# A change to a kernel

A Trainium2 kernel in raw Bass. Each change is traced through the code before it is run; then its result is given, and at the end why.

## The inputs

From the reference program:

~~~python
kernel_name = 'mk_gnn_resnorm_d2_gnn_r8_118ed0'
~~~

The reference program's inputs, by name, type and shape:

~~~text
x: float32 [6250, 256]
src: int32 [106250]
dst: int32 [106250]
edge_weight: float32 [106250]
edge_weight_n2: float32 [106250]
L0_gnn_gamma: float32 [256]
L0_gnn_beta: float32 [256]
L0_gnn_W_in: float32 [256, 256]
L0_gnn_b_in: float32 [256]
L0_gnn_W_out: float32 [256, 256]
L0_gnn_b_out: float32 [256]
L0_gnn_W_x2i: float32 [512, 512]
L0_gnn_b_x2i: float32 [512]
L0_gnn_W_h2h: float32 [256, 512]
L1_gnn_weight: float32 [256, 256]
L1_gnn_bias: float32 [256]
~~~

## The kernel

This version passes the check below. Parts that the changes do not touch are left out, as marked.

~~~python
import concourse.bass as bass
import concourse.mybir as mybir
from contextlib import ExitStack
P = 128
N, D, E = 6250, 256, 106250
NT = -(-N // P)
NTP = NT + 1
FULL = N // P
TAIL = N - FULL * P
CPG = 4
GE = CPG * P
NG = -(-(E // GE + NT) // 8) * 8
NG_PLAIN = -(-(-(-E // GE)) // 8) * 8
NC = NG * CPG
NM = NG_PLAIN * CPG
# ... lines 16 to 20 left out
MW = 260
MROWS = NG * GE
# ... lines 23 to 26 left out
RING = 4
# ... lines 28 to 30 left out
PARTS = E // GE + NT
# ... lines 32 to 34 left out
FIRST_END = E // GE
# ... lines 36 to 43 left out
    def __init__(self, engine, semaphore, base=0):
        self.engine, self.semaphore, self.base, self.n = engine, semaphore, base, 0
# ... lines 46 to 49 left out
def need(engine, semaphore, value):
    if not isinstance(value, int) or value > 0:
        engine.wait_ge(semaphore, value)
def is_tile(t):
    return not isinstance(t, int) or 0 <= t < NT
def over_tiles(engine, step, after=0, lag=1, turn=2):
# ... lines 56 to 58 left out
    with engine.Fori(peeled, FULL // turn) as i:
# ... lines 60 to 63 left out
def gnn_program(nc, x, src, dst, edge_weight, edge_weight_n2, gamma, beta, w_in, b_in, w_out, b_out,
                w_x2i, b_x2i, w_h2h, w_l1, b_l1, out):
    ctx = ExitStack()
    with ctx:
# ... lines 68 to 75 left out
        S = Semaphores()
# ... lines 77 to 79 left out
        records = dram("records", [NG * GE, 4])
# ... lines 81 to 86 left out
        arena = sb("arena", [P, COLUMNS_W + X_AT + 4160])
        columns, work = arena[:, 0:COLUMNS_W], arena[:, COLUMNS_W:COLUMNS_W + X_AT + 4160]
        def area(at, shape, dt=F32):
            n = 1
            for d in shape:
                n *= d
            v = work[:, at:at + n]
            if len(shape) == 2:
                v = v.rearrange("p (a b) -> p a b", b=shape[1])
            elif len(shape) == 3:
                v = v.rearrange("p (a b c) -> p a b c", b=shape[1], c=shape[2])
            return v if dt == F32 else v.bitcast(dt)
# ... lines 99 to 113 left out
        raw_si, raw_di = area(0, [NC], I32), area(NC, [NC], I32)
        raw_place = slot_f
        raw = [area(2 * NC, [NC]), half_unit, area(X_AT - 2 * NC, [NC]), area(X_AT - NC, [NC])]
# ... lines 117 to 131 left out
        ident, ones, upper = sb("ident", [P, P]), sb("ones", [P, P]), sb("upper", [P, P])
        iota = sb("iota", [P, P])
# ... lines 134 to 139 left out
        pcol = sb("pcol", [P, 1])
# ... lines 141 to 148 left out
        part_wins = sb("part_wins", [1, PARTS // 4], I32)
        two_dests = sb("two_dests", [1, NU // 2], I32)
        dlow, dhigh = sb("dlow", [P, 2]), sb("dhigh", [P, 2])
        dlowi, dwini = sb("dlowi", [P, 2], I32), sb("dwini", [P, 2], I32)
        wide, widest = sb("wide", [P, 2]), sb("widest", [P, 1])
        flag = sb("flag", [1, 1], I32)
        low_tab = sb("low_tab", [1, NG], I32)
        low_two = sb("low_two", [1, NG // 2], I32)
        four_wins = sb("four_wins", [1, NU // 4], I32)
        wins_f = part_c(11)[0:1, 0:NU // 4]
        parts_f = part_c(11)[0:1, 2 * P:2 * P + PARTS // 4]
        pair_row = sb("pair_row", [1, NU // 2], I32)
        zeros = sb("zeros", [P, 1, MW])
        stage = sb("stage", [P, RING, CPG], I32)
        bn6, mv, rstd = sb("bn6", [P, 2, 6]), sb("mv", [P, 4, 2]), sb("rstd", [P, 4, 1])
        mv_all, rstd_all = kept[:, 0:2 * NT].rearrange("p (t k) -> p t k", k=2), kept[:, 2 * NT:3 * NT]
        big = area(0, [RING, CPG, MW])
# ... lines 166 to 173 stand in the diff
        pair = area(hot_at + 2048, [RING, 4, MW])
        gates_in = columns[:, 8 * D:8 * D + GATES * 4 * D].rearrange("p (k n) -> p k n", k=GATES)
        ub, gb = area(2048, [2, 2 * D]), area(3072, [2, 2 * D])
        st = area(hot_at, [2, 4, P])
        node_rows = area(hot_at + 2048, [2, D])
        result = wx[:, :, :].rearrange("p k (u d) -> p (k u) d", d=D)
        xn, hn = area(hot_at + 1024, [2, D]), area(hot_at + 1536, [2, D])
        shifted = area(hot_at + 1024, [2, 2 * D])
        mean_t = area(hot_at + 2048, [2, P])
        turned = area(hot_at + 1024, [4, 2, P])
        last_hot = [hot[:, k, :, :] for k in range(2)] + [area(hot_at + 2304 + k * GE, [CPG, P]) for k in range(LAST_HOTS - 2)]
        last_rows = arena[:, BACK_W:BACK_W + LAST_ROWS * CPG * D].rearrange("p (k c) -> p k c", k=LAST_ROWS)
        assert LAST_ROWS & LAST_ROWS - 1 == 0 and BACK_W <= 4 * D + NC and BACK_W + LAST_ROWS * CPG * D <= COLUMNS_W + 2048
        assert PARTS % (4 * RING) == 0 and PARTS <= NG
        slot_row = low_tab[0:1, 0:PARTS]
        parts_i, parts_n = (area(hot_at + 4928 + k * PARTS, [PARTS])[0:1, :] for k in range(2))
        xs, xt = area(X_AT, [RING, 2 * D]), area(X_AT + 3904, [D])
        shift_t, bio_t, w_t = area(X_AT + 2048, [2, P]), area(X_AT + 2304, [4, P]), area(X_AT + 2880, [8, P])
        const_row = xs[0:1, 2:4, :]
        in_sums = node_a[:, :, :].rearrange("p t d -> p (t d)").rearrange("p (k n) -> p k n", k=2)
        low_tiles = NTP // 2
        in_w_row = flat_c[0:1, low_tiles * MW:low_tiles * MW + NTP * P]
        in_w = sb("in_w", [P, NT])
        neg_mean = in_w
# ... lines 198 to 203 stand in the diff
            return ctx.enter_context(nc.psum_tensor(name, [P, n * 2 * D], F32))
        banks23, banks67 = bank("ps23", 2), bank("ps67", 2)
        ps = [bank("ps0"), bank("ps1")] + [banks23[:, k * 2 * D:(k + 1) * 2 * D] for k in range(2)] + [bank("ps4"), bank("ps5")]
        ps += [banks67[:, k * 2 * D:(k + 1) * 2 * D] for k in range(2)]
        unit, picked = banks23[:, 0:NM], banks67[:, 0:NM]
        numbers_in, numbers_out = banks67[:, NM:NM + P], ps[6][:, D + P:2 * D]
        def tile_of(table, t, d=D):
            return table[:, bass.ds(t, 1), 0:d].rearrange("p o d -> p (o d)")
        def row_view(v):
            return v.rearrange("(o n) -> o n", o=1)
        edges = ((src, raw_si, "ends_loaded"), (dst, raw_di, "ends_loaded"),
                 (edge_weight, raw[2], "weight_loaded"), (edge_weight_n2, raw[3], "weight_loaded"))
        PLAIN, ALL = NG_PLAIN // RING, NG // RING
        PAIRS = NU // 2
        def pairs_of(g):
            done = [(n * PAIRS + RING * (PLAIN - FIRST) - 1) // (RING * (PLAIN - FIRST)) for n in (g - RING * FIRST, g + 1 - RING * FIRST)]
            return list(range(max(done[0], 0), min(done[1], PAIRS)))
# ... lines 221 to 254 left out
        def _(sp):
            sp.wait_ge(S["pads_set"], 1)
            full2 = (E - P * GE) // GE
            even = full2 // 16 * 16
            for a, to, loaded in edges:
                v = to.rearrange("p (h q) -> p h q", h=2)
                rows = a[0:(P + full2) * GE].rearrange("(g q) -> g q", q=GE)
# ... lines 262 to 265 left out
            with sp.If(general):
                sp.wait_ge(S["re_empty"], 1)
                for g in range(NG // 16):
                    sp.dma_start(records[g * 16 * GE:(g + 1) * 16 * GE, :].rearrange("(p q) k -> p (q k)", p=P),
                                 rec[:, 0:16 * GE // P, :].rearrange("p q k -> p (q k)")).then_inc(S["re_cleared"], 16)
                sp.wait_ge(S["re_put"], 16 * NC)
                rv = records.rearrange("(h g q) k -> h g (q k)", h=2, q=GE)
# ... lines 273 to 292 left out
            sp.dma_start(const_rows.rearrange("(o k) n -> o (k n)", o=1), const_row.rearrange("p k n -> p (k n)")).then_inc(S["const_moved"], 16)
            sp.wait_ge(S["const_moved"], 16)
            def out_loads(g, s):
                need(sp, S["out_mm"], g - RING + 1)
                r = nc.sync.value_load(low_tab[0:1, bass.ds(g, 1)]).with_bounds(min_val=0, max_val=N - P)
                sp.dma_start(tab[:, s, :], x[bass.ds(r, P), :]).then_inc(S[f"out_load{s}"], 16)
            def out_turn(i, first=False):
                for s in range(RING):
                    out_loads(RING * i + s, s)
                    if first and s == 1:
                        sp.wait_ge(S["prep_mm"], 4)
                        sp.dma_start(cx, x[0:P, :]).then_inc(S["cx_loaded"], 16)
                        sp.wait_ge(S["slots_ready"], 1)
                        sp.dma_start(in_w_row.rearrange("p (k d) -> p k d", d=D),
                                     zeros[0:1, :, 0:D].broadcast_to([1, NTP * P // D, D])).then_inc(S["row_cleared"], 16)
                    if s == (3 if first else 2) and is_tile(i):
                        sp.wait_ge(S["c_h"], i + 1)
                        sp.wait_ge(S["c_turned"], i + 1)
                        if isinstance(i, int) and i + 1 == FULL:
                            sp.dma_start(cx[0:TAIL, :], x[FULL * P:N, :]).then_inc(S["cx_loaded"], 16)
                        elif is_tile(i + 1):
                            sp.dma_start(cx, x[bass.ds((i + 1) * P, P), :]).then_inc(S["cx_loaded"], 16)
                    if s == 3 and is_tile(i):
                        sp.wait_ge(S["c_sum"], i + 1)
                        sp.dma_start(gate_rows[bass.ds(i * P, P), :], cg).then_inc(S["c_stored"], 16)
            out_turn(0, first=True)
            for i in range(1, FULL - 1):
                out_turn(i)
            for i in range(FULL - 1, PLAIN):
                out_turn(i)
            with sp.If(general):
                with sp.Fori(PLAIN, ALL) as i:
                    for s in range(RING):
                        out_loads(RING * i + s, s)
            for k in range(RING):
                sp.wait_ge(S[f"sent{k}"], 16 * CPG * PLAIN)
            with sp.If(general):
                for k in range(RING):
                    sp.wait_ge(S[f"sent{k}"], 16 * CPG * ALL)
            def back_load(q, k):
                need(sp, S["back_mm"], 2 * (q - RING + 1))
                need(sp, S["back_kept"], 2 * (q - RING + 1))
                units = units_of(nc.sync, q)
# ... lines 336 to 341 stand in the diff
                for k in range(RING):
                    back_load(RING * i + k, k)
            def gates_load(t, s):
                need(sp, S["gate_sums"], t - GATES + 1)
                need(sp, S["xn_made"], t - GATES + 1)
                sp.dma_start(gates_in[:, s, 0:3 * D], gate_rows[bass.ds(t * P, P), :]).then_inc(S[f"gates_load{s}"], 16)
                if isinstance(t, int) and t == FULL:
                    sp.dma_start(gates_in[0:TAIL, s, 3 * D:4 * D], x[FULL * P:N, :]).then_inc(S[f"gates_load{s}"], 16)
                else:
                    sp.dma_start(gates_in[:, s, 3 * D:4 * D], x[bass.ds(t * P, P), :]).then_inc(S[f"gates_load{s}"], 16)
            sp.wait_ge(S["w_turned"], 1)
            sp.dma_start(w1[:, :, :], w_l1.rearrange("(k p) n -> p k n", p=P)).then_inc(S["weights"], 16)
            sp.dma_start(b1_b[:, :], row_view(b_l1).broadcast_to([P, D])).then_inc(S["weights"], 16)
            sp.wait_ge(S["c_stored"], 16 * NT)
            sp.wait_ge(S["sums_done"], 1)
            sp.dma_start(const_b.rearrange("p k n -> p (k n)"),
                         const_rows.rearrange("(o k) n -> o (k n)", o=1).broadcast_to([P, 4 * D])).then_inc(S["const_moved"], 16)
# ... lines 359 to 364 left out
            with sp.Fori(3, SPANS) as i:
# ... lines 366 to 383 left out
        def _(pool):
            link = Chain(pool, S["constants"])
            nc.gpsimd.memset(ones[:, :], 1.0)
            link(nc.gpsimd.memset(ident[:, :], 0.0))
            link(nc.gpsimd.affine_select(out=ident[:, :], in_=ident[:, :], compare_op=ALU.not_equal, fill=1.0,
# ... lines 389 to 393 left out
            nc.gpsimd.iota(iota[:, :], [[1, P]], base=0, channel_multiplier=0, allow_small_or_imprecise_dtypes=True)
            nc.gpsimd.iota(iota_u, [[UR, NU]], base=0, channel_multiplier=0, allow_small_or_imprecise_dtypes=True)
            nc.gpsimd.iota(pcol[:, :], [[0, 1]], base=0, channel_multiplier=1, allow_small_or_imprecise_dtypes=True)
            nc.gpsimd.iota(iota_w[:, :], [[1, NTP]], base=0, channel_multiplier=0,
# ... lines 398 to 400 left out
            with pool.If(general):
                pool.wait_ge(S["re_cleared"], 16 * (NG // 16))
                with pool.Fori(0, NC // RING) as i:
                    pool.wait_ge(S["re_staged"], i + 1)
                    pool.sem_inc(S["may"], 1)
                    for j in range(RING):
                        nc.gpsimd.indirect_dma_start(
                            out=records, out_offset=bass.IndirectOffsetOnAxis(ap=stage[:, j, 0:1], axis=0),
                            in_=rec_put[:, j, :], in_offset=None, bounds_check=NG * GE - 1, oob_is_err=False).then_inc(S["re_put"], 16)
            def gather(s, ids):
                for j in range(CPG):
                    nc.gpsimd.indirect_dma_start(
                        out=big[:, s, j, 0:D], out_offset=None, in_=x,
                        in_offset=bass.IndirectOffsetOnAxis(ap=ids[:, j:j + 1], axis=0)).then_inc(S[f"in_rows{s}"], 16)
            def scatter(s, ids):
                for j in range(CPG):
                    nc.gpsimd.indirect_dma_start(
                        out=messages, out_offset=bass.IndirectOffsetOnAxis(ap=ids[:, j:j + 1], axis=0),
                        in_=big[:, s, j, :], in_offset=None).then_inc(S[f"sent{s}"], 16)
# ... lines 420 to 431 left out
            with pool.If(general):
                with pool.Fori(PLAIN, ALL) as i:
# ... lines 434 to 438 left out
                for k in range(RING):
                    pool.wait_ge(S[f"sent{k}"], 16 * CPG * ALL)
            for g in range(RING * FIRST, NG_PLAIN):
                if g < RING * (FIRST + 1):
                    pool.wait_ge(S[f"sent{g % RING}"], 16 * CPG * PLAIN)
# ... lines 444 to 446 left out
            with pool.If(general):
                with pool.Fori(PLAIN, ALL) as i:
                    for s in range(RING):
                        pool.wait_ge(S["in_staged"], RING * (i - PLAIN) + s + 1)
# ... lines 451 to 480 left out
        def _(act):
            full2 = (E - P * GE) // GE
            rest = E - (P + full2) * GE
            act.wait_ge(S["pads_set"], 1)
            even = full2 // 16 * 16
            for a, to, loaded in edges:
                v = to.rearrange("p (h q) -> p h q", h=2)
                act.dma_start(v[even:full2, 1, :],
                              a[(P + even) * GE:(P + full2) * GE].rearrange("(g q) -> g q", q=GE)).then_inc(S[loaded], 16)
                act.dma_start(v[full2:full2 + 1, 1, 0:rest],
                              a[(P + full2) * GE:E].rearrange("(g q) -> g q", g=1)).then_inc(S[loaded], 16)
            act.wait_ge(S["constants"], 5)
            nc.scalar.activation(node_a[:, CLEARED:NTP, :], zeros[:, :, 0:D].broadcast_to([P, NTP - CLEARED, D]),
                                 ACT.Copy).then_inc(S["sums_cleared"], 1)
            act.wait_ge(S["weight_loaded"], 16 * 8)
            for d, s in ((wio[:, :, 0:D], w_in.rearrange("(k p) n -> p k n", p=P)),
# ... lines 497 to 499 left out
                         (gamma_b[:, :], row_view(gamma).broadcast_to([P, D])),
                         (beta_b[:, :], row_view(beta).broadcast_to([P, D])),
                         (bio_b[:, 0:D], row_view(b_in).broadcast_to([P, D])),
                         (bio_b[:, D:2 * D], row_view(b_out).broadcast_to([P, D])),
                         (bx_b, row_view(b_x2i).broadcast_to([P, 2 * D]))):
# ... lines 505 to 511 left out
            def in_scale(i, s):
                act.wait_ge(S[f"in_rows{s}"], (i + 1) * 16 * CPG)
                for j in range(CPG):
                    last = nc.scalar.activation(big[:, s, j, 0:D], big[:, s, j, 0:D], ACT.Copy,
# ... lines 516 to 520 left out
            for n in range(4):
                act.wait_ge(S["weights_turned"], n + 1)
                to = carried[:, n % 2 * NC // 2:(n % 2 + 1) * NC // 2, 1 - n // 2]
                nc.scalar.activation(to.rearrange("p (g j) -> p g j", j=CPG), ps[4 + n % 2][:, :].rearrange("p (j g) -> p g j", j=CPG),
                                     ACT.Copy).then_inc(S["weights_copied"], 1)
# ... lines 526 to 528 left out
            nc.scalar.activation(ident_lines, ident[:, :], ACT.Copy)
            nc.scalar.activation(place_lines, raw_place, ACT.Copy).then_inc(S["weights_copied"], 1)
# ... lines 531 to 542 left out
            def weights_turned():
                act.wait_ge(S["prep_mm"], 1)
                nc.scalar.activation(w_t[:, 0:4, :], ps[3][:, :].rearrange("p (k n) -> p k n", k=4), ACT.Copy)
                nc.scalar.activation(w_t[:, 4:8, :], ps[0][:, :].rearrange("p (k n) -> p k n", k=4), ACT.Copy).then_inc(S["prep_out"], 1)
            def biases_turned():
                act.wait_ge(S["prep_mm"], 2)
                nc.scalar.activation(bio_t, ps[1][:, :].rearrange("p (k n) -> p k n", k=4), ACT.Copy).then_inc(S["prep_out"], 1)
            def constants():
                act.wait_ge(S["prep_mm"], 3)
                act.wait_ge(S["x_sq_used"], XPAIRS + 1)
                for k in range(2):
                    last = nc.scalar.activation(const_row[:, k, :], ps[2 * k][0:1, :], ACT.Copy)
# ... lines 555 to 559 left out
                        step()
            for i in range(PREP + 5, FIRST - 1):
                scale_turn(i)
            for s in range(RING - 1):
                in_scale(FIRST - 1, s)
            def out_messages(i, s):
                g = RING * i + s
                act.wait_ge(S["out_mm"], g + 1)
                need(act, S[f"sent{s}"], i * 16 * CPG)
                for j in range(CPG):
                    b = ps[2 * (s % 2) + j // 2]
                    last = nc.scalar.activation(big[:, s, j, 0:D], b[:, (j % 2) * D:(j % 2 + 1) * D], ACT.Copy,
                                                scale=carried[:, bass.ds(g * CPG + j, 1), 0])
                last.then_inc(S["out_msg"], 1)
            def out_turn(i, tiles, first=False):
                for s in range(RING):
                    if not (first and s < 2):
                        out_messages(i, s)
# ... lines 578 to 584 stand in the diff
            out_turn(0, True, first=True)
            for i in range(1, NT):
                out_turn(i, True)
            for i in range(NT, PLAIN):
                out_turn(i, False)
            with act.If(general):
                with act.Fori(PLAIN, ALL) as i:
                    out_turn(i, False)
            def keep(q, k):
                v = nc.scalar.value_load(two_dests[0:1, bass.ds(q, 1)]).with_bounds(min_val=0, max_val=(CPG // 2 * PARTS - 1) * (1 + (1 << UNIT_BITS)))
                to = [(v & ((1 << UNIT_BITS) - 1)).with_bounds(min_val=0, max_val=CPG // 2 * PARTS - 1),
                      (v >> UNIT_BITS).with_bounds(min_val=0, max_val=CPG // 2 * PARTS - 1)]
                units = units_of(nc.scalar, q)
                act.wait_ge(S["back_rel"], q + 1)
                for u in range(2):
                    need(act, S["back_kept"], 2 * q + u)
                    nc.scalar.activation(back_ids[:, bass.ds(units[u], 1), :].rearrange("p o j -> p (o j)"),
                                         pair[:, k, 2 * u:2 * u + 2, D + 3], ACT.Copy)
                    nc.scalar.activation(back_units[:, bass.ds(to[u], 1), :, :].rearrange("p o j k -> p (o j) k"),
                                         pair[:, k, 2 * u:2 * u + 2, D + 1:D + 3], ACT.Copy).then_inc(S["back_kept"], 1)
# ... lines 605 to 608 left out
            nc.scalar.activation(columns[:, 0:BACK_W].rearrange("p (a b) -> p a b", b=D),
                                 zeros[:, :, 0:D].broadcast_to([P, BACK_W // D, D]), ACT.Copy).then_inc(S["back_cleared"], 1)
# ... lines 611 to 615 left out
            with act.If(general):
                with act.Fori(PLAIN, ALL) as i:
# ... lines 618 to 620 left out
            def gates_step(t, s):
                r = 1 - s
                if is_tile(t):
                    need(act, S["e_turned"], t - 1)
                    act.sem_inc(S["may"], 1)
                    nc.scalar.activation(node_rows[:, s, :], tile_of(node_c, t), ACT.Copy).then_inc(S["e_rows"], 1)
                if is_tile(t - 1):
                    need(act, S["e_mm"], t - 2)
                    nc.scalar.activation(st[:, r, 0:2, :], in_sums[:, :, bass.ds((t - 1) * P, P)], ACT.Copy)
                    act.wait_ge(S["e_turned"], t)
                    nc.scalar.activation(st[:, r, 2:4, :], halves(ps[r][:, 0:D]), ACT.Copy).then_inc(S["e_out"], 1)
                if is_tile(t - 3):
# ... lines 633 to 637 left out
                    nc.scalar.activation(in_sums[:, :, bass.ds((t - 3) * P, P)], halves(zeros[:, 0, 0:D]), ACT.Copy).then_inc(S["in_cleared"], 1)
# ... lines 639 to 645 left out
            with act.Fori(2, SPANS) as i:
# ... lines 647 to 684 left out
            def turned_out(t):
# ... lines 686 to 688 left out
                nc.scalar.activation(turned[:, t % 4, :, :], halves(ps[4 + t % 2][:, 0:D]), ACT.Copy).then_inc(S["e_out"], 1)
# ... lines 690 to 704 left out
        def _(pe):
# ... lines 706 to 717 left out
            with pe.If(general):
                for n in range(8):
                    if n:
                        pe.wait_ge(S["re_copied"], n)
                    for j in range(CPG):
                        last = nc.tensor.transpose(ps[6][:, j * P:(j + 1) * P], by_chunk(raw[n // 2])[:, n % 2, j, :], ident[:, :])
# ... lines 724 to 726 left out
                for j in range(CPG):
                    last = nc.tensor.transpose(ps[6][:, j * P:(j + 1) * P], by_chunk(raw[0])[:, 1, j, :], ident[:, :])
                last.then_inc(S["re_turned"], 1)
            pe.wait_ge(S["edges_final"], 1)
            def turn(to, v, half, turned):
                for j in range(CPG):
                    last = nc.tensor.transpose(to[:, j * P:(j + 1) * P], by_chunk(v)[:, half, j, :], ident[:, :])
# ... lines 734 to 743 left out
            def in_mm(i, s):
# ... lines 745 to 748 left out
                for k in range(2):
                    for j in range(CPG):
                        last = nc.tensor.matmul(ps[4 + h][:, k * P:(k + 1) * P], big[:, s, j, k * P:(k + 1) * P],
# ... lines 752 to 758 left out
            def x_sum(i, s):
                pe.wait_ge(S[f"xs_loaded{s}"], 16 * i)
                nc.tensor.matmul(ps[0][:, :], ones[:, :], xs[:, s, :], start=isinstance(i, int) and i == 1 and s == 0, stop=False).then_inc(S["x_used"], 1)
            def x_square_sum(i, s):
                pe.wait_ge(S["x_sq"], RING * (i - X_SHIFT) + s - 1)
                nc.tensor.matmul(ps[1][:, :], ones[:, :], xs[:, (s - 2) % RING, :], start=isinstance(i, int) and i == X_SHIFT and s == 2,
# ... lines 765 to 793 left out
            def turn_affine():
                pe.wait_ge(S["x_var"], 3)
                for k in range(2):
                    nc.tensor.transpose(ps[0][:, k * P:(k + 1) * P], scale_b[:, k * P:(k + 1) * P], ident[:, :])
                for k in range(2):
                    last = nc.tensor.transpose(ps[0][:, (2 + k) * P:(3 + k) * P], mean_b[:, k * P:(k + 1) * P], ident[:, :])
                last.then_inc(S["affine_turned"], 1)
            def shift_products():
# ... lines 802 to 806 left out
                for to, c in ((ps[3], 0), (ps[0], D)):
                    for k in range(2):
                        for m in range(2):
                            last = nc.tensor.transpose(to[:, (2 * k + m) * P:(2 * k + m + 1) * P],
                                                       wio[:, k, c + m * P:c + (m + 1) * P], ident[:, :])
                last.then_inc(S["prep_mm"], 1)
            def turn_biases():
                pe.wait_ge(S["biases"], 1)
                for k in range(4):
                    last = nc.tensor.transpose(ps[1][:, k * P:(k + 1) * P], bio_b[:, k * P:(k + 1) * P], ident[:, :])
# ... lines 817 to 821 left out
                last.then_inc(S["prep_mm"], 1)
            def constants_and_in():
                pe.wait_ge(S["prep_out"], 2)
                for c in range(2):
                    for m in range(2):
                        nc.tensor.matmul(ps[2 * c][:, :], bio_t[:, 2 * c + m, :], wx[:, 2 * c + m, :], start=m == 0, stop=m == 1)
                weight_products(0)
            def weights_out():
                pe.wait_ge(S["w_scaled"], 1)
                weight_products(1)
            prep = {PREP: turn_affine, PREP + 1: shift_products, PREP + 2: turn_biases, PREP + 3: constants_and_in, PREP + 4: weights_out}
            for i in range(RANKED, FIRST - 1):
                in_turn(i)
                if i in prep:
                    prep[i]()
            def spread_places(g, to):
                need(pe, S["out_hot"], g)
# ... lines 839 to 849 stand in the diff
                                            tab[:, g % RING, :], start=True, stop=True)
                last.then_inc(S["out_mm"], 1)
            def out_turn(i, tiles, first=False):
                for s in range(RING):
                    g, h = RING * i + s, s % 2
                    if not (first and s < 2):
                        out_mm(g, h)
                    if s % 2:
# ... lines 858 to 880 stand in the diff
                    if g + 2 < NG_PLAIN:
                        spread_places(g + 2, ps[5])
                    elif NG_PLAIN <= g < NG - 1:
                        spread_places(g + 1, ps[5])
            pe.wait_ge(S["weights_copied"], 5)
# ... lines 886 to 896 stand in the diff
            for i in range(1, NT):
                out_turn(i, True)
            for i in range(NT, PLAIN):
                out_turn(i, False)
            with pe.If(general):
                spread_places(NG_PLAIN, ps[5])
                for i in range(PLAIN, ALL):
                    out_turn(i, False)
            pe.wait_ge(S["w_summed"], 2)
            nc.tensor.matmul(ps[6][:, 0:NU], ones[0:1, :], bx_b[0:1, 0:NU], start=True, stop=True).then_inc(S["w_turned"], 1)
            for t in range(NT):
                last = nc.tensor.matmul(ps[4][:, t:t + 1], in_w_row[:, t * P:(t + 1) * P], ones[0:1, 0:1], start=True, stop=True)
            last.then_inc(S["w_turned"], 1)
            def back_mm(q, k):
                pe.wait_ge(S["back_hot"], q + 1)
                for u in range(2):
                    need(pe, S["back_added"], 2 * q + u - 3)
# ... lines 914 to 919 left out
            pe.wait_ge(S["w_summed"], 3)
# ... lines 921 to 925 left out
            with pe.If(general):
                with pe.Fori(PLAIN, ALL) as i:
                    in_turn(i)
            def gates_step(t, s):
                if is_tile(t):
                    pe.wait_ge(S["e_rows"], t + 1)
                    need(pe, S["e_out"], t - 1)
                    for k in range(2):
                        last = nc.tensor.transpose(ps[s % 2][:, k * P:(k + 1) * P], node_rows[:, s % 2, k * P:(k + 1) * P], ident[:, :])
# ... lines 935 to 975 left out
            def pairs(i, s):
                if s % 2:
                    pair_sum(2 * (i - SUMMED - 1) + s // 2, s // 2, first=isinstance(i, int) and i == SUMMED + 1 and s == 1)
# ... lines 979 to 986 left out
            for k in range(2):
                nc.tensor.transpose(ps[6][:, k * P:(k + 1) * P], mean_b[:, k * P:(k + 1) * P], ident[:, :])
                last = nc.tensor.transpose(ps[7][:, k * P:(k + 1) * P], scale_b[:, k * P:(k + 1) * P], ident[:, :])
# ... lines 990 to 995 left out
            def turn_final(t):
# ... lines 997 to 999 left out
                for k in range(2):
                    last = nc.tensor.transpose(ps[4 + t % 2][:, k * P:(k + 1) * P], node_a[:, t, k * P:(k + 1) * P], ident[:, :])
# ... lines 1002 to 1025 left out
        def _(dve):
            link = Chain(dve, S["dve_chain"])
            V = nc.vector
            V.memset(raw_si[:, GE:2 * GE], NT * P)
            V.memset(raw_di[:, GE:2 * GE], N - 1)
            V.memset(raw[2][:, GE:2 * GE], 0.0)
            V.memset(raw[3][:, GE:2 * GE], 0.0)
# ... lines 1033 to 1056 left out
            with dve.If(general):
                sub = Chain(dve, S["re_chain"])
                r4 = rec[:, 0:16 * GE // P, :]
# ... lines 1060 to 1076 left out
                sub(V.tensor_scalar(win_b, win_b, float(NT), None, ALU.is_equal))
                sub(V.tensor_tensor(win, win, win_b, ALU.add))
                sub(V.memset(rank, 0.0))
                with dve.Fori(0, NTP) as w:
                    chain = Chain(dve, S["re_count"], w * 4)
                    chain(V.tensor_scalar(mask, win, iota_w[:, bass.ds(w, 1)], None, ALU.is_equal))
# ... lines 1083 to 1089 left out
                sub(V.tensor_scalar(aligi[:, :], aligi[:, :], ~(GE - 1), None, ALU.bitwise_and))
                sub(V.tensor_scalar(alig[:, :], aligi[:, :], float(GE), None, ALU.add))
# ... lines 1092 to 1094 left out
                with dve.Fori(0, NTP) as w:
                    chain = Chain(dve, S["re_base"], w * 2)
                    chain(V.tensor_scalar(mask, win, iota_w[:, bass.ds(w, 1)], basew[:, bass.ds(w, 1)], ALU.is_equal, ALU.mult))
# ... lines 1098 to 1105 left out
                with dve.Fori(1, NC // RING) as i:
# ... lines 1107 to 1116 left out
                for hh in range(2):
                    v = raw[1][:, hh * GE:(hh + 1) * GE]
# ... lines 1119 to 1132 left out
                with dve.Fori(0, PACKED) as k:
                    chain = Chain(dve, S["re_count"], NTP * 4 + k * 4)
                    chain(V.scalar_tensor_tensor(m, half_x, iota_w[:, bass.ds(k, 1)], unit_x, ALU.is_equal, ALU.mult))
                    chain(V.tensor_tensor_scan(c, m, m, 0.0, ALU.add, ALU.max))
                    V.tensor_copy(rest_cnt[:, bass.ds(k, 1)], c[:, NX - 1:NX])
                    chain(V.scalar_tensor_tensor(m, half_x, iota_w[:, bass.ds(k, 1)], c, ALU.is_equal, ALU.mult))
# ... lines 1139 to 1164 left out
            for hh in range(2):
                c = slice(hh * GE, (hh + 1) * GE)
# ... lines 1167 to 1179 left out
            V.tensor_copy(numbers_in, iota[:, :])
# ... lines 1181 to 1184 left out
            def x_shift(i, s):
                def run():
                    dve.wait_ge(S[f"xs_loaded{s}"], 16 * (i - X_SHIFT + XPAIRS // RING + 1))
                    mean = mean_b[:, :].rearrange("p (o d) -> p o d", o=1).broadcast_to([P, 2, D])
# ... lines 1189 to 1225 left out
            def hot_in(g, s, numbers):
                need(dve, S["in_mm"], g - 1)
                V.tensor_tensor(hot[:, s % 2, :, :], numbers[:, :].rearrange("p (o n) -> p o n", o=1).broadcast_to([P, CPG, P]),
                                place[:, bass.ds(g * CPG, CPG)].rearrange("p (c o) -> p c o", o=1).broadcast_to([P, CPG, P]),
                                ALU.is_equal).then_inc(S["in_hot"], 1)
# ... lines 1231 to 1239 left out
            def in_turn(i, beside=(), first=False, last=False, between=None, numbers=numbers_in):
                for s in range(RING):
                    g = RING * i + s
                    hot_in(g, s, numbers)
# ... lines 1244 to 1258 left out
            def staged_turn(i):
                return not isinstance(i, int) or i >= PLAIN
# ... lines 1261 to 1265 left out
            def rank_steps(k):
# ... lines 1267 to 1271 left out
                def pick():
                    V.tensor_scalar(cnt[:, bass.ds(k, 1)], picked[:, NM - 1:NM], rest_cnt[:, bass.ds(k, 1)], None, ALU.add).then_inc(S["rank_chain"], 1)
                    dve.wait_ge(S["rank_chain"], k * 5 + 4)
                    return V.scalar_tensor_tensor(picked, half_win_m, iota_w[:, bass.ds(k, 1)], picked, ALU.is_equal, ALU.mult)
                return [step(0, lambda: V.scalar_tensor_tensor(picked, half_win_m, iota_w[:, bass.ds(k, 1)], unit,
                                                               ALU.is_equal, ALU.mult)),
                        step(1, lambda: V.tensor_tensor_scan(picked, picked, zeros[:, 0, 0:1].broadcast_to([P, NM]), 0.0, ALU.add, ALU.max)),
                        step(2, pick),
                        step(4, lambda: V.tensor_tensor(rank_m, rank_m, picked, ALU.add))]
            def base_steps(k):
# ... lines 1282 to 1286 left out
                return [step(0, lambda: V.tensor_scalar(picked, upper_m, delta[:, k:k + 1], basew[:, k:k + 1], ALU.mult, ALU.add)),
                        step(1, lambda: V.scalar_tensor_tensor(picked, half_win_m, iota_w[:, k:k + 1], picked, ALU.is_equal, ALU.mult)),
# ... lines 1289 to 1330 left out
            def tile_ends():
                link(V.tensor_tensor(diag[:, :], ends[:, :], ident[:, 0:NTP], ALU.mult))
# ... lines 1333 to 1335 left out
                link(V.tensor_scalar(dlowi[:, 0:1], dwini[:, 0:1], ~(GE - 1), None, ALU.bitwise_and))
                V.tensor_copy(wide[:, 0:1], dwini[:, 1:2])
                link(V.tensor_copy(wide[:, 1:2], dlowi[:, 0:1]))
            def unit_ends():
                V.scalar_tensor_tensor(endcol[:, :], pcol[:, :], float(UR), wide[:, 0:1], ALU.mult, ALU.add)
                link(V.scalar_tensor_tensor(endcol_g[:, :], pcol[:, :], float(GE), wide[:, 1:2], ALU.mult, ALU.add))
                V.tensor_scalar(endcol[:, :], endcol[:, :], float(UR), None, ALU.add)
                link(V.tensor_scalar(endcol_g[:, :], endcol_g[:, :], float(GE), None, ALU.add))
                link(V.tensor_scalar(mask[:, 0:NU], iota_u, endcol[:, :], None, ALU.is_ge))
            def group_ends():
                for k in range(PARTS // P):
                    last = V.tensor_scalar(iota_g[:, k * P:(k + 1) * P], iota[:, :], float(GE), float(k * P * GE), ALU.mult, ALU.add)
# ... lines 1348 to 1368 left out
            def free_groups():
                f = row_f[:, 0:FREED]
                link(V.scalar_tensor_tensor(f, iota_g[0:1, 0:FREED], 1.0 / GE, ps[2][0:1, 0:FREED], ALU.mult, ALU.add))
# ... lines 1372 to 1394 left out
                V.tensor_scalar(h, a, 7, 1, ALU.logical_shift_right, ALU.bitwise_and)
                link(V.tensor_scalar(a, a, ~(UR - 1), None, ALU.bitwise_and))
                link(V.tensor_tensor(m, m, h, ALU.bitwise_or))
                link(V.tensor_tensor(a, a, m, ALU.bitwise_or))
            def main_slots(lo, hi):
                turn_slots(link, slot[:, lo:hi], rank[:, lo:hi], mask_i[:, lo:hi], scan_i[:, lo:hi])
            def first_slots():
                dve.wait_ge(S["weights_copied"], 5)
                dve.wait_ge(S["base_chain"], 3 * PACKED + 1)
                dve.wait_ge(S["weights_copied"], 4)
                main_slots(0, RING * CPG)
                dve.sem_inc(S["slots_ready"], 1)
            def add_weights(i, s):
                g = RING * i + s
                lows = two_lows(i, s)
                dve.wait_ge(S["w_mm"], g + 2)
                for k in range(2):
# ... lines 1412 to 1430 stand in the diff
                for s in range(RING):
                    g, h = RING * i + s, s % 2
                    if not (isinstance(i, int) and i == 0 and s < 2):
                        out_hots(i, s)
                    if s == 2:
                        add_weights(i, 0)
                    elif s == 0 and not first:
                        add_weights(i - 1, 2)
                    if s == 0 and tiles:
                        chain = Chain(dve, S["c_chain"], i)
                        dve.wait_ge(S["cx_loaded"], (i + 1) * 16)
                        need(dve, S["c_stored"], i * 16)
                        row = cg[:, 2 * D:3 * D]
                        chain(V.tensor_tensor(row, cx, scale_b[:, :], ALU.mult))
                        V.tensor_tensor(row, row, mean_b[:, :], ALU.add).then_inc(S["c_h"], 1)
                    if s == 2 and tiles:
                        dve.wait_ge(S["c_mm"], i + 1)
                        V.tensor_tensor(cg[:, 0:2 * D], ps[7][:, :], bx_b, ALU.add).then_inc(S["c_sum"], 1)
            def last_in_turn():
                left = [step for k in range((FIRST - 1 - RANKED) * BASES_T, PACKED) for step in base_steps(k)]
                assert not left
                g = RING * (FIRST - 1)
                hot_in(g, 0, numbers_in)
                lows = two_lows(FIRST - 2, 2)
                add_in(g - 1, 3, lows[1])
# ... lines 1456 to 1462 stand in the diff
                add_in(g + 1, 1, lows[1])
# ... lines 1464 to 1470 stand in the diff
            dve.wait_ge(S["in_added"], RING * FIRST)
            link(V.tensor_copy(numbers_out, iota[:, :]))
            dve.wait_ge(S["row_cleared"], 16)
            out_turn(0, True, first=True)
            main_slots(RING * CPG, NM)
            for i in range(1, NT):
                out_turn(i, True)
            n = PLAIN - NT
            for i in range(n):
                V.memset(node_c[:, i * low_tiles // n:(i + 1) * low_tiles // n, :], 0.0).then_inc(S["sums_zeroed"], 1)
                out_turn(NT + i, False)
            add_weights(PLAIN - 1, 2)
            with dve.If(general):
                sub = Chain(dve, S["re_base"], 2 * NTP)
                code, free = (bio_b[:, k * NX:(k + 1) * NX].bitcast(I32) for k in range(2))
                win_x, m = ps[6][:, 0:NX], bio_b[:, NX:2 * NX]
                sub(V.tensor_copy(code, rest_code))
                sub(V.tensor_scalar(free, code, 10, None, ALU.logical_shift_right))
                sub(V.tensor_copy(win_x, free))
                sub(V.tensor_scalar(code, code, 1023, None, ALU.bitwise_and))
                sub(V.tensor_copy(rest_code, code))
                sub(V.tensor_scalar(rest_code, rest_code, -1.0, 1.0, ALU.mult, ALU.add))
                sub(V.tensor_tensor(diag[:, :], basew[:, :], cnt[:, :], ALU.add))
                with dve.Fori(0, NTP) as w:
                    chain = Chain(dve, S["re_base"], 2 * NTP + 7 + 2 * w)
                    chain(V.tensor_scalar(m, win_x, iota_w[:, bass.ds(w, 1)], diag[:, bass.ds(w, 1)], ALU.is_equal, ALU.mult))
# ... lines 1497 to 1503 stand in the diff
                for k in range(RING):
                    dve.wait_ge(S[f"sent{k}"], 16 * CPG * ALL)
            dve.wait_ge(S["w_added"], NG_PLAIN)
            dve.sem_inc(S["w_summed"], 1)
            iota_ps = ps[7][:, 0:P]
            link(V.tensor_copy(iota_ps, iota[:, :]))
            def rel_pair(q):
                k, n = q % RING, q // RING + 1
                dve.wait_ge(S[f"back_load{k}"], 32 * n)
                v = pair[:, k, :, D + 2].rearrange("p (u j) -> p u j", u=2)
                base = ps[6][:, 2 * q:2 * q + 2].rearrange("p (u o) -> p u o", o=1).broadcast_to([P, 2, 2])
                V.tensor_tensor(v, v, base, ALU.subtract).then_inc(S["back_rel"], 1)
            def hot_back(q, k):
                dve.wait_ge(S["back_rel"], q + 1)
                need(dve, S["back_mm"], 2 * (q - RING + 1))
                V.tensor_tensor(hot_b[k], iota_ps[:, :].rearrange("p (o n) -> p o n", o=1).broadcast_to([P, CPG, P]),
                                pair[:, k, :, D + 2:D + 3].broadcast_to([P, CPG, P]), ALU.is_equal).then_inc(S["back_hot"], 1)
# ... lines 1521 to 1562 left out
            dve.sem_inc(S["w_summed"], 1)
# ... lines 1564 to 1569 left out
            V.tensor_copy(in_w[:, :], ps[4][:, 0:NT]).then_inc(S["w_summed"], 1)
# ... lines 1571 to 1576 left out
            with dve.If(general):
                in_start(PLAIN)
                in_turn(PLAIN, first=True, numbers=iota_ps)
                with dve.Fori(PLAIN + 1, ALL - 1) as i:
                    in_turn(i, numbers=iota_ps)
                in_turn(ALL - 1, last=True, numbers=iota_ps)
                in_end(ALL)
# ... lines 1584 to 1594 left out
            for k in range(PARTS // P):
                c = slice(k * P, (k + 1) * P)
                last = V.scalar_tensor_tensor(parts_n[:, c], iota[0:1, :], float(k * P + 1), parts_n[:, c], ALU.add, ALU.subtract)
            link(last)
            link(V.tensor_copy(slot_row, parts_n))
            dve.wait_ge(S["const_moved"], 32)
# ... lines 1601 to 1631 left out
            def gates_loads(t):
                if isinstance(t, int):
# ... lines 1634 to 1663 left out
            with dve.Fori(3, SPANS) as i:
# ... lines 1665 to 1691 left out
            def shift_pair(k, s):
                need(dve, S["x1_sq_used"], k - 1)
                mean = mean_b[:, :].rearrange("p (o d) -> p o d", o=1).broadcast_to([P, 2, D])
# ... lines 1695 to 1721 left out
            def add_shift(t, n):
                bias = b1_b[:, :].rearrange("p (o d) -> p o d", o=1).broadcast_to([P, n, D])
                o = node_c[:, bass.ds(t, n), 0:D]
                V.tensor_tensor(o, o, bias, ALU.add).then_inc(S["x1_biased"], 1)
                dve.wait_ge(S["x1_biased"], 3 * (t // 2 if isinstance(t, int) else now[0] - SHIFTS) + 1)
# ... lines 1727 to 1745 left out
            def hot_second(g, j):
                if j == 0:
                    need(dve, S["second_mm"], g - LAST_HOTS + 1)
                hot_j = V.tensor_scalar(last_hot[g % LAST_HOTS][:, j, :], iota[:, :], back[:, g * CPG + j:g * CPG + j + 1, 1],
                                        back[:, g * CPG + j:g * CPG + j + 1, 0], ALU.is_equal, ALU.mult)
# ... lines 1751 to 1844 left out
~~~

## The check

Each version is built for the chip and then run in the instruction-level simulator with its race detector on. The run must end, and the outputs must be finite and agree with the reference within bounds. A version can fail by a data race, a semaphore race, a deadlock, NaN or inf, wrong values, a read of memory that it has not written, or a refusal by the build. The simulator fills memory that was never written with NaN and refuses most reads of bytes that still belong to an earlier tile.

## Change 1, to the kernel above

~~~diff
--- before.py
+++ after.py
@@ -166,8 +166,7 @@
         hot_at = RING * CPG * MW
         hot = area(hot_at, [2, CPG, P])
         hot_b = [area(hot_at + 1024 + k * GE, [CPG, P]) for k in range(2)] + [v.rearrange("p (a b) -> p a b", b=P) for v in (bio_b, bx_b)]
-        hot_w = area(hot_at + 1024, [2, CPG, P])
-        hot_ahead = area(hot_at + 4928, [GE])
+        hot_w = [area(at, [CPG, P]) for at in (hot_at + 1024, hot_at + 1024 + GE, hot_at + 4928, hot_at + 4928 + GE)]
         tab = area(hot_at + 2048, [RING, D])
         extra = hot_at + 3584
         cx, cg, ct = (area(extra + a, [n]) for a, n in ((0, D), (D, 3 * D), (4 * D, D)))
@@ -198,6 +197,7 @@
         const_b = area(0, [2, 2 * D])
         def hot_flat(h):
             return hot[:, h, :, :].rearrange("p a b -> p (a b)")
+        out_tables = [area(hot_at + 3072, [GE]), hot_flat(0), hot_flat(1)]
         def halves(v):
             return v.rearrange("p (k n) -> p k n", k=2)
         def bank(name, n=1):
@@ -336,6 +336,7 @@
                 for u in range(2):
                     sp.dma_start(pair[:, k, 2 * u:2 * u + 2, :].rearrange("p j c -> p (j c)"),
                                  message_units[bass.ds(units[u], 1), :, :].rearrange("o p c -> p (o c)")).then_inc(S[f"back_load{k}"], 16)
+            sp.wait_ge(S["w_summed"], 1)
             for k in range(RING):
                 back_load(k, k)
             for i in range(1, PAIRS // RING):
@@ -578,7 +579,7 @@
                     if s == 0 and tiles:
                         act.wait_ge(S["c_turned"], i + 1)
                         need(act, S["c_mm"], i)
-                        nc.scalar.activation(ct, ps[4][:, D:2 * D], ACT.Copy).then_inc(S["c_out"], 1)
+                        nc.scalar.activation(ct, ps[7][:, 0:D], ACT.Copy).then_inc(S["c_out"], 1)
             out_messages(0, 0)
             in_scale(FIRST - 1, RING - 1)
             out_messages(0, 1)
@@ -839,11 +840,11 @@
                 p, h = g % P, g // P
                 nc.tensor.matmul(to[:, :], ident_lines[:, p:p + 1].broadcast_to([P, P]), place_lines[:, h * GE:(h + 1) * GE],
                                  start=True, stop=True).then_inc(S["places_spread"], 1)
-            def out_mm(g, h, hots=None):
+            def out_mm(g, h):
                 pe.wait_ge(S[f"out_load{g % RING}"], (g // RING + 1) * 16)
                 pe.wait_ge(S["out_hot"], g + 1)
                 need(pe, S["out_msg"], g - 1)
-                hots = hot_flat(h) if hots is None else hots
+                hots = out_tables[g % 3]
                 for j in range(CPG):
                     b = ps[2 * h + j // 2]
                     last = nc.tensor.matmul(b[:, (j % 2) * D:(j % 2 + 1) * D], hots[:, j * P:(j + 1) * P],
@@ -858,23 +859,20 @@
                         pe.wait_ge(S["w_hot"], g + 1)
                         pe.wait_ge(S["out_carried"], g + 1)
                         need(pe, S["w_added"], g - 1)
-                        if s == 1 and tiles:
-                            pe.wait_ge(S["c_out"], i + 1)
                         for k in range(2):
                             for j in range(CPG):
-                                last = nc.tensor.matmul(ps[4][0:1, k * P:(k + 1) * P], big[:, s - 1 + k, j, D + 1:D + 2], hot_w[:, k, j, :],
+                                last = nc.tensor.matmul(ps[4][0:1, k * P:(k + 1) * P], big[:, s - 1 + k, j, D + 1:D + 2], hot_w[s - 1 + k][:, j, :],
                                                         start=j == 0, stop=j == CPG - 1)
                             last.then_inc(S["w_mm"], 1)
                     if s == 0 and tiles:
                         pe.wait_ge(S["cx_loaded"], (i + 1) * 16)
                         need(pe, S["c_out"], i)
-                        need(pe, S["w_added"], g)
+                        need(pe, S["c_sum"], i)
                         for k in range(2):
-                            last = nc.tensor.transpose(ps[4][:, (2 + k) * P:(3 + k) * P], cx[:, k * P:(k + 1) * P], ident[:, :])
+                            last = nc.tensor.transpose(ps[7][:, k * P:(k + 1) * P], cx[:, k * P:(k + 1) * P], ident[:, :])
                         last.then_inc(S["c_turned"], 1)
                     if s == 1 and tiles:
                         pe.wait_ge(S["c_out"], i + 1)
-                        need(pe, S["c_sum"], i)
                         for k in range(2):
                             last = nc.tensor.matmul(ps[7][:, :], ct[:, k * P:(k + 1) * P], wh[:, k, :], start=k == 0, stop=k == 1)
                         last.then_inc(S["c_mm"], 1)
@@ -886,11 +884,11 @@
             pe.wait_ge(S["base_chain"], 3 * PACKED + 1)
             spread_places(0, ps[6])
             in_mm(FIRST - 1, 0)
-            out_mm(0, 0, hot_ahead)
+            out_mm(0, 0)
             spread_places(1, ps[6])
             in_mm(FIRST - 1, 1)
             in_mm(FIRST - 1, 2)
-            out_mm(1, 1, hot_flat(0))
+            out_mm(1, 1)
             in_mm(FIRST - 1, RING - 1)
             pe.wait_ge(S["in_added"], RING * FIRST)
             out_turn(0, True, first=True)
@@ -1412,19 +1410,19 @@
                     need(dve, S["w_added"], g + k)
                     o = in_w_row[:, bass.ds(lows[k], P)]
                     V.tensor_tensor(o, o, ps[4][0:1, k * P:(k + 1) * P], ALU.add).then_inc(S["w_added"], 1)
-            def out_hots(i, s, numbers=numbers_out, hots=None):
+            def out_hots(i, s, numbers=numbers_out):
                 g, h = RING * i + s, s % 2
                 dve.wait_ge(S["places_spread"], g + 1)
-                need(dve, S["out_mm"], 2 if isinstance(i, int) and g == 2 else g - 1)
-                spread = ps[5] if hots is None else ps[6]
-                V.tensor_scalar(hot_flat(h) if hots is None else hots, spread[:, :], pcol[:, :], None, ALU.is_equal).then_inc(S["out_hot"], 1)
+                need(dve, S["out_mm"], g - 2)
+                spread = ps[5] if g >= 2 else ps[6]
+                V.tensor_scalar(out_tables[g % 3], spread[:, :], pcol[:, :], None, ALU.is_equal).then_inc(S["out_hot"], 1)
                 need(dve, S[f"sent{s}"], i * 16 * CPG)
                 carry = V.tensor_copy(big[:, s, :, D:D + RW], carried[:, bass.ds(g * CPG, CPG), :])
                 if staged_turn(i):
                     carry = V.tensor_copy(stage[:, s, :], slot[:, bass.ds(g * CPG, CPG)])
                 carry.then_inc(S["out_carried"], 1)
-                need(dve, S["w_mm"], g - 1)
-                V.tensor_tensor(hot_w[:, h, :, :], numbers.rearrange("p (o n) -> p o n", o=1).broadcast_to([P, CPG, P]),
+                need(dve, S["w_mm"], g - RING + 1)
+                V.tensor_tensor(hot_w[s], numbers.rearrange("p (o n) -> p o n", o=1).broadcast_to([P, CPG, P]),
                                 place[:, bass.ds(g * CPG, CPG)].rearrange("p (c o) -> p c o", o=1).broadcast_to([P, CPG, P]),
                                 ALU.is_equal).then_inc(S["w_hot"], 1)
             def out_turn(i, tiles, first=False):
@@ -1456,7 +1454,8 @@
                 first_slots()
                 hot_in(g + 1, 1, numbers_in)
                 scale_product(1)
-                out_hots(0, 0, iota[:, :], hot_ahead)
+                dve.wait_ge(S["const_moved"], 16)
+                out_hots(0, 0, iota[:, :])
                 lows = two_lows(FIRST - 1, 0)
                 add_in(g, 0, lows[0])
                 hot_in(g + 2, 2, numbers_in)
@@ -1464,7 +1463,7 @@
                 hot_in(g + 3, 3, numbers_in)
                 lows = two_lows(FIRST - 1, 2)
                 add_in(g + 2, 2, lows[0])
-                out_hots(0, 1, iota[:, :], hot_flat(0))
+                out_hots(0, 1, iota[:, :])
             assert PREP + 5 == FIRST - 1
             last_in_turn()
             in_end(FIRST)
@@ -1497,7 +1496,7 @@
                     chain(V.tensor_tensor(rest_code, rest_code, m, ALU.add))
                 turn_slots(Chain(dve, S["re_base"], 4 * NTP + 7), slot[:, NM:NC], rest_code, code, free)
                 out_turn(PLAIN, False, first=True)
-                with dve.Fori(PLAIN + 1, ALL) as i:
+                for i in range(PLAIN + 1, ALL):
                     out_turn(i, False)
                 add_weights(ALL - 1, 2)
                 dve.wait_ge(S["w_added"], NG)
~~~

### Trace

1. Hunks in order.
- `hot_w`: four tables of [CPG, P] at hot_at+1024, +1536, +4928, +5440; `hot_ahead` goes.
- `out_tables`: three tables, at hot_at+3072, `hot_flat(0)` and `hot_flat(1)`.
- SP: `sp.wait_ge(S["w_summed"], 1)` before the first `back_load`.
- ACT: `ct` is copied from `ps[7][:, 0:D]` instead of `ps[4][:, D:2 * D]`.
- PE `out_mm`: table `out_tables[g % 3]`.
- PE `out_turn`: `hot_w[s - 1 + k]`; the c_out wait before the w matmuls goes; cx transposes move to ps[7]; `need(w_added, g)` becomes `need(c_sum, i)`, and the c_sum wait at s == 1 goes.
- PE prologue: `out_mm(0, 0)` and `out_mm(1, 1)` lose their table argument.
- DVE `out_hots`: waits `out_mm >= g - 2` and `w_mm >= g - 3`, picks ps[6] for g < 2.
- DVE `last_in_turn`: adds a wait on const_moved 16.
- DVE general branch: the Fori becomes a Python range.

2. Addresses. hot_at = 4*4*260 = 4160 and GE = 512. Relative to hot_at: hot 0..1024, hot_w[0..1] 1024..2048, tab 2048..3072, out_tables[0] 3072..3584, cx/cg/ct 3584..4864, hot_w[2..3] 4928..5952. These are disjoint. Does 5952 fit in `work`? `pair` is [4,4,260] = 4160 words from 2048, so it already reaches 6208 in the same arena. No growth.

3. What older data lives under the new tables? X_AT is left out, but `pair` forces X_AT + 4160 >= hot_at + 6208, so X_AT >= hot_at + 2048. At the lowest value, xs is 2048..4096, `const_row` (xs[2:4]) 3072..4096, and w_t 4928..5952. out_tables[0] then lies on const_row, and hot_w[2..3] on w_t.

4. Can `out_hots(0, 0, ...)` overwrite const_row before the DMA reads it, or xs[2] before PE reads it? DVE now runs `dve.wait_ge(S["const_moved"], 16)` first. The first const DMA supplies that 16. ACT's `constants` wrote that row after `act.wait_ge(S["x_sq_used"], XPAIRS + 1)`, so the square sums precede it too. The second const_moved DMA follows `c_stored` of all NT tiles, which needs DVE's later c_sum, so its increments cannot meet this wait. Blocking: SP issues the DMA ahead of every out_load, and ACT's constants belong to an earlier turn. The DMA's exact predecessor wait is in left-out lines.

5. Can hot_w[2] and hot_w[3] be written while PE still reads w_t? Their first write is `out_hots(0, 2)`, in out_turn(0). Before it, at s == 0, DVE does `dve.wait_ge(S["cx_loaded"], (i + 1) * 16)` with i = 0. SP issues that load after `sp.wait_ge(S["prep_mm"], 4)`, which stands after both weight products. DVE has also passed in_added for turn FIRST-1, whose in_mm stands behind weights_out in PE order, and the Trainium skill's TensorE page says matmuls complete in program order. Ordered.

6. Out-table rotation. g=0 uses table 0, g=1 hot[0], g=2 hot[1], g=3 table 0, g=4 hot[0]. The previous user of g's table is g-3, finished when out_mm >= g-2: g=3 waits 1, g=4 waits 2, g=207 waits 205. For g=1, hot[0] was last read by in_mm(FIRST-1, 2); the previous version wrote the same buffer at this very place, after `add_in(g + 2, 2, ...)`. For g=2, hot[1] was last read by in_mm(FIRST-1, 3), and DVE has waited `in_added >= RING * FIRST`. PE uses the same g % 3 and waits out_hot g+1.

7. Spread banks. spread_places(0) and (1) go to ps[6], later ones to ps[5]; `spread = ps[5] if g >= 2 else ps[6]` matches. Reuse is held by `need(pe, S["out_hot"], g)`. In the general part spread_places(208, ps[5]) and g+1 onward also use ps[5].

8. hot_w rotation. Slot s was last used by g-4; w_mm gets one increment per k, so group g-4 is done at g-3, the new wait. PE at odd s reads slots s-1 and s after w_hot g+1. Matching.

9. The looser w_mm wait also guarded something else: the carry copy writes big[:, s, :, D:D+RW], whose column D+1 the w matmul of g-4 reads. Is it still ordered? The carry precedes the w_mm wait in its own call, so earlier waits must supply w_mm >= g-3. For g=4i, add_weights(i-1, 0) waited 4(i-1)+2 = 4i-2 against 4i-3 needed. After out_hots(i, 0), add_weights(i-1, 2) waits 4i; g=4i+1 needs 4i-2, g=4i+2 needs 4i-1, g=4i+3 needs 4i. At i=1, s=0: 2 against 1. At PLAIN, `add_weights(PLAIN - 1, 2)` has given 4*PLAIN. All covered by program order.

10. ps[4] now holds only w sums in this phase. PE waits w_added >= g-1 before the next pair; DVE waits w_mm g+2 before reading either half. Removing the c_out wait leaves no ACT reader of ps[4] there.

11. ps[7]. Before turn 0: numbers_in sits in banks67 columns 832..960, that is ps[7] 320..448. Its last reader is hot_in of the last in group; PE waits in_added RING*FIRST first. In turn i: the transposes wait c_sum i (DVE read of turn i-1 over) and c_out i; ACT copies after c_turned i+1; c_mm waits c_out i+1; DVE reads after c_mm i+1. One party touches the bank at a time. Columns 0:256 of the transposes are overwritten by c_mm with start at k == 0. Any cycle? c_sum i comes at s == 2 of DVE turn i-1 and needs c_mm i, w_mm and hots that PE has issued by s == 1 of that turn. None. `iota_ps` is written after the last c_sum.

12. Back phase. `pair` covers 2048..6208, thus out_tables[0] and hot_w[2..3]. out_mm is over by the `sent` waits (messages follow out_mm). The w matmuls are covered by the new SP wait: DVE increments w_summed after `dve.wait_ge(S["w_added"], NG_PLAIN)`, and on the general branch after w_added NG. DVE does not need back loads before that increment, and the later increments come behind it on the same engine. It neither hangs nor lets a load in early.

13. General loop: g % 3 and g >= 2 need integers, and the range over 53..63 supplies them; PE already used a range there. staged_turn(int) gives i >= PLAIN, true. ACT keeps Fori, where no table index appears; the semaphore counts are the same.

14. Weighing. No fault was found. The riskiest new access is the write of out_tables[0] over const_row, closed by `dve.wait_ge(S["const_moved"], 16)`; next is the carry copy under the looser w_mm wait, closed by add_weights. The remaining doubt lies in left-out buffers that might share hot_at+3072..3584 or 5440..5952. The forecast is that the version passes.

Verdict before the run: it passes the check (chance of passing: 83 in 100).

### Result

The version passed the check.

## Why change 1 passed

A near version failed with a data race:

~~~text
RaceCondition: Single-core race (core 0)
WRITE(arena) without proper synchronization with prior op READ(arena) which is PE instruction #2829, but this WRITE is only synchronized with PE instructions through #2828. The current op is SDMA packets on HWDGE queue of SP (qSPDynamicHW) engines 0,1,2,3,4,5,6,7,8,9,10,11,12,13,14,15 (#372 on engine 0).
Prior Instruction I-36108 :  PE Matmult wait:S[w_added]>=206 out=[dt.float32@ps4_set:[[512, 1], [1, 128]]] in=[dt.float32@arena_set+17280:[[18560, 128], [1, 128]], dt.float32@arena_set+10529:[[18560, 128], [1, 1]]] start_tensor_calc=True stop_tensor_calc=False tile_size=(128, 32) tile_position=(0, 0) 
[cut]
~~~

From that version to this one:

~~~diff
--- before.py
+++ after.py
@@ -337,4 +337,5 @@
                     sp.dma_start(pair[:, k, 2 * u:2 * u + 2, :].rearrange("p j c -> p (j c)"),
                                  message_units[bass.ds(units[u], 1), :, :].rearrange("o p c -> p (o c)")).then_inc(S[f"back_load{k}"], 16)
+            sp.wait_ge(S["w_summed"], 1)
             for k in range(RING):
                 back_load(k, k)
~~~

The riskiest place is the start of the back phase. `pair` begins at hot_at+2048 and is 4*4*260 = 4160 words long. It therefore covers the new `hot_w[2]` and `hot_w[3]` (hot_at+4928 to 5952) and `out_tables[0]`.

In the near version SP reached `back_load` after its `sent` waits. A message leaves after `out_mm` and ACT's scaling. Nothing printed makes `sent` wait for the last pair of w matmuls, which PE issues after the last `out_mm`, though the scatter's own waits are left out.

The message names the pair: an SP DMA write against a PE matmul with `wait:S[w_added]>=206`. That is g = 207, first trip k = 0. Its operand at +10529 is `big[:, 2, 0, D + 1:D + 2]`, work offset 2*1040+257 = 2337, so the columns take 8192 words. The operand at +17280 is then work offset 9088 = 4160+4928, `hot_w[2]`. `pair` starts at 8192+6208 = 14400, so the table begins at its word 2880, in slot 2.

`sp.wait_ge(S["w_summed"], 1)` closes this. DVE increments it after `dve.wait_ge(S["w_added"], NG_PLAIN)`, that is 208, and each addition follows its `w_mm`. DVE needs no back load before that increment, so nothing hangs.

The earlier kernel kept both `hot_w` tables below hot_at+2048, outside `pair`. The deciding rule, that a buffer's last reader must be ordered before the DMA reusing its bytes, comes from the message and the code.

On a chip. No chip run of this version is shown, and a pass in the simulator leaves that open.

The trace in hindsight. The forecast was right. Step 12 decided it: it found `pair` over the new tables, took `out_mm` as over by the `sent` waits, and named the SP wait for the w matmuls.

Step 14 ranked the `const_row` overlap and the carry copy first, although the near version broke at step 12's place. Step 3 left X_AT at a lower bound; the message's row of 18560 gives 18560-8192-4160 = 6208, exactly hot_at+2048, so its overlaps are real.

Step 4 left the const DMA's predecessor open, and step 5 relied on the left-out body of `weight_products`. The pass settles these, and step 14's doubt about left-out sharers, for the simulated run.

To carry over. When a table is moved or added in a shared arena, list every later buffer over the same bytes and check that the wait guarding its first DMA write covers that table's own last reader, not just another consumer from the same phase.
